# A change to a kernel

A Trainium2 kernel in raw Bass. Each change is traced through the code before it is run; then its result is given, and at the end why.

## The inputs

The reference program's inputs, by name, type and shape:

~~~text
x: float32 [16, 64, 512]
ctx_1024: float32 [16, 1601, 256]
L0_xattn_Wq: float32 [512, 512]
L0_xattn_bq: float32 [512]
L0_xattn_Wk: float32 [256, 512]
L0_xattn_bk: float32 [512]
L0_xattn_Wv: float32 [256, 512]
L0_xattn_bv: float32 [512]
L0_xattn_Wkv_dca: float32 [256, 1024]
L0_xattn_bkv_dca: float32 [1024]
L0_xattn_qn_w: float32 [32]
L0_xattn_qn_b: float32 [32]
L0_xattn_kn_w: float32 [32]
L0_xattn_kn_b: float32 [32]
L0_xattn_kn_dca_w: float32 [32]
L0_xattn_kn_dca_b: float32 [32]
L0_xattn_Wo: float32 [512, 512]
L0_xattn_bo: float32 [512]
L0_attn_q_project: float32 [2048, 512]
L0_attn_k_project: float32 [512, 512]
L0_attn_v_project: float32 [512, 512]
L0_attn_q_bias: float32 [2048]
L0_attn_k_bias: float32 [512]
L0_attn_v_bias: float32 [512]
L0_attn_o_project: float32 [512, 2048]
L0_attn_ln_weight: float32 [512]
L0_ffn_router_w: float32 [8, 512]
L0_ffn_w1: float32 [2048, 512]
L0_ffn_b1: float32 [2048]
L0_ffn_w2: float32 [512, 2048]
L0_ffn_b2: float32 [512]
~~~

## The kernel

This version passes the check below. Parts that the changes do not touch are left out, as marked.

~~~python
from contextlib import ExitStack
import numpy as np
import concourse.bass as bass
from concourse import mybir
F32 = mybir.dt.float32
I32 = mybir.dt.int32
F32R = mybir.dt.float32r
ALU = mybir.AluOpType
ACT = mybir.ActivationFunctionType
AX = mybir.AxisListType
P = 128
B, S, H = 16, 64, 512
# ... lines 13 to 36 left out
KTS = (KTILES + 1) // 2
# ... lines 38 to 54 left out
def stage_a(nc, qT, ident, a):
    with ExitStack() as ctx:
# ... lines 57 to 98 left out
        def _(dve):
            v = nc.vector
            link = chain(dve, s_ch)
            def normalise(hf):
                ts = range(hf * HT, (hf + 1) * HT)
                for t in ts:
                    if t % 2 == 0:
                        dve.wait_ge(s_x[t // 2], 16)
                    link(v.bn_stats(stats[:, t, :], x[:, t, :]))
                for t in ts:
                    link(v.bn_aggr(mv[:, t, :], stats[:, t, :]))
                of = slice(hf * HT, (hf + 1) * HT)
                link(v.tensor_scalar(v1[:, of], mv[:, of, 1], LN_EPS, None, ALU.add))
                rsqrt(link, v, v1[:, of], r1[:, of], t1[:, of])
                for t in ts:
                    v.tensor_scalar(xn[:, t, :], x[:, t, :], mv[:, t, 0:1], r1[:, t:t + 1],
                                    ALU.subtract, ALU.mult).then_inc(xn_ready, 1)
# ... lines 116 to 122 left out
                sqh = sq[:, :, :].rearrange("p t (h d) -> p (t h) d", d=XD)[:, of, :]
                link(v.tensor_reduce(qm[:, of], heads, AX.X, ALU.add))
                link(v.tensor_scalar(qm[:, of], qm[:, of], -1.0 / XD, None, ALU.mult))
                mean = qm[:, of].rearrange("p (n o) -> p n o", o=1).broadcast_to([P, HT * XH, XD])
                v.tensor_tensor(heads, heads, mean, ALU.add).then_inc(q_centred, 1)
                dve.wait_ge(q_squared, hf + 1)
                link(v.tensor_reduce(qv[:, of], sqh, AX.X, ALU.add))
                link(v.tensor_scalar(qv[:, of], qv[:, of], 1.0 / XD, QK_EPS, ALU.mult, ALU.add))
                rsqrt(link, v, qv[:, of], qr[:, of], qt[:, of])
                for t in range(hf * HT, (hf + 1) * HT):
                    ht = q[:, t, :].rearrange("p (h d) -> p h d", d=XD)
                    rt = qr[:, t * XH:(t + 1) * XH].rearrange("p (n o) -> p n o", o=1).broadcast_to([P, XH, XD])
                    v.tensor_tensor(ht, ht, rt, ALU.mult).then_inc(qn_ready, 1)
            normalise(0)
            normalise(1)
            dve.wait_ge(s_w, 80)
            queries(0)
            queries(1)
        @block.scalar
        def _(act):
            def transposed(t):
                act.wait_ge(xT_ready, t + 1)
                if t >= 2:
                    act.wait_ge(q_ready, t - 1)
                nc.scalar.activation(xnT[:, t % 2, :, :].rearrange("p c n -> p (c n)"), ps_t[t % 2][:, :],
                                     ACT.Copy).then_inc(xT_copied, 1)
            def squares(hf):
                act.wait_ge(q_centred, hf + 1)
                of = slice(hf * HT, (hf + 1) * HT)
                nc.scalar.activation(sq[:, of, :], q[:, of, :], ACT.Square).then_inc(q_squared, 1)
            for t in range(TILES):
                transposed(t)
            squares(0)
            act.wait_ge(s_w, 80)
            for t in range(TILES):
                if t == HT:
                    squares(1)
                act.wait_ge(qT_ready, t + 1)
                nc.scalar.activation(qT[:, :, t * P:(t + 1) * P],
                                     ps_t[t % 2][:, :].rearrange("p (g n) -> p g n", n=P), ACT.Identity,
                                     bias=qnb[:, 0:1], scale=qnw[:, 0:1]).then_inc(qT_copied, 1)
        @block.tensor
        def _(pe):
            pe.wait_ge(s_w, 80)
            def project(t):
                pe.wait_ge(xT_copied, t + 1)
                if t >= 4:
                    pe.wait_ge(q_copied, t - 3)
                for c in range(HC):
                    last = nc.tensor.matmul(ps_q[t % 4][:, :], xnT[:, t % 2, c, :], wq[:, c, :],
                                            start=c == 0, stop=c == HC - 1)
                last.then_inc(q_ready, 1)
            for t in range(TILES):
                pe.wait_ge(xn_ready, t + 1)
                if t >= 2:
                    pe.wait_ge(xT_copied, t - 1)
                for c in range(HC):
                    last = nc.tensor.transpose(ps_t[t % 2][:, c * P:(c + 1) * P], xn[:, t, c * P:(c + 1) * P],
                                               ident[:, :])
                last.then_inc(xT_ready, 1)
                if t:
                    project(t - 1)
            project(TILES - 1)
            for t in range(TILES):
                pe.wait_ge(qn_ready, t + 1)
                pe.wait_ge(xT_copied, TILES)
                if t >= 2:
                    pe.wait_ge(qT_copied, t - 1)
                for g in range(HC):
                    last = nc.tensor.transpose(ps_t[t % 2][:, g * P:(g + 1) * P], q[:, t, g * P:(g + 1) * P],
                                               ident[:, :])
                last.then_inc(qT_ready, 1)
def bank_uses(more):
    order = [("V", m) for m in range(KTS)]
    if more:
        order += [("K", m) for m in range(KTS)]
    order += [("P", s) for s in range(AHEAD)]
    for s in range(STEPS):
        if more:
            order += [("T", j) for j in range(KTS) if KEY_STEPS[j] == s]
# ... lines 203 to 209 stand in the diff
        def sb(name, shape, dt=F32):
            return ctx.enter_context(nc.sbuf_tensor(name, shape, dt))
        def sem(name):
            return ctx.enter_context(nc.semaphore(name))
        HW = 8 * XD
        yh, yl = sb("yh", [P, KDC, KCOLS], F32R), sb("yl", [P, KDC, KCOLS], F32R)
        yraw = sb("yraw", [P, 2, KDC, 4 * P])
        yd = sb("yd", [P, KDC, LAST])
        wh, wl = sb("wh", [P, KDC, 2, 2 * HW], F32R), sb("wl", [P, KDC, 2, 2 * HW], F32R)
        wd = sb("w_dca", [P, KDC, 2, 2 * HW])
        bkm = sb("bk_main", [P, 2, HW])
        bkd = sb("bk_dca", [P, 2, HW])
        cols = sb("cols", [P, 12])
        mean_w, mean_b = sb("mean_w", [P, 2 * KDC, 8]), sb("mean_b", [P, 2 * 8])
        Kc = sb("Kc", [P, KTILES, HW])
        Sq = sb("Sq", [P, KTILES, HW])
        Kf = sb("Kf", [P, 2, 2, 2 * P])
        kTh, kTl = sb("kTh", [P, 2, KCOLS], F32R), sb("kTl", [P, 2, KCOLS], F32R)
        Vh, Vl = sb("Vh", [P, KTILES, HW], F32R), sb("Vl", [P, KTILES, HW], F32R)
        qb = sb("qb", [P, 2, 2, P])
        qbh, qbl = sb("qbh", [P, 2, 2, P], F32R), sb("qbl", [P, 2, 2, P], F32R)
        Pr = sb("Pr", [P, PAIRS, KCOLS])
        PTh, PTl = sb("PTh", [P, AHEAD, 4 * P], F32R), sb("PTl", [P, AHEAD, 4 * P], F32R)
        nb = sb("nb", [P, PAIRS, 4])
        nbs = sb("nbs", [P, PAIRS, 2])
        sums = sb("sums", [P, PAIRS, 3])
        linv = sb("linv", [P, PAIRS, 2])
        NV = KTILES * 8
        var, rst, ntmp = sb("var", [P, NV]), sb("rst", [P, NV]), sb("ntmp", [P, NV])
        ps_s = ctx.enter_context(nc.psum_tensor("ps_s", [P, 4, 512], F32))
        ps_w = [ctx.enter_context(nc.psum_tensor(f"ps_w{i}", [P, 512], F32)) for i in range(3)]
        ps_v = ctx.enter_context(nc.psum_tensor("ps_v", [P, 512], F32))
        s_w = sem("b_w")
        s_y = [sem(f"b_y{c}") for c in range(4)]
        s_q = sem("b_q")
        dve_chain = sem("dve_chain")
        centred = sem("centred")
        w_ready, pads_zero, yh_ready, y_split = sem("w_ready"), sem("pads_zero"), sem("yh_ready"), sem("y_split")
        filled, read = [sem(f"filled{i}") for i in range(3)], [sem(f"read{i}") for i in range(3)]
        s_done, bias_ready, exp_done, linv_ready, p_scaled = (
            sem("s_done"), sem("bias_ready"), sem("exp_done"), sem("linv_ready"), sem("p_scaled"))
        vh_ready, kf_ready, kh_ready, kl_ready = sem("vh_ready"), sem("kf_ready"), sem("kh_ready"), sem("kl_ready")
        sq_done, sums_done, var_ready, kn_ready = sem("sq_done"), sem("sums_done"), sem("var_ready"), sem("kn_ready")
        ph_ready, pv_done, ctx_copied, qb_ready = sem("ph_ready"), sem("pv_done"), sem("ctx_copied"), sem("qb_ready")
        Y0 = tuple(range(0, KTILES, 4))
        block = ctx.enter_context(nc.Block())
        def units(body, fori):
            with fori(0, B - 1) as i:
                body(i * 2, 0, True)
                body(i * 2, 1, True)
            body(2 * (B - 1), 0, True)
            body(2 * (B - 1), 1, False)
        FULL, ENDING = bank_uses(True), bank_uses(False)
        IN_SLOT = [len(range(i, len(FULL), 3)) for i in range(3)]
        IN_PROLOGUE = [len(range(i, len(PROLOGUE), 3)) for i in range(3)]
        def use(U, kind, j, more=True):
            if U is None:
                n = PROLOGUE.index((kind, j))
                return n % 3, n // 3
            n = (FULL if more else ENDING).index((kind, j))
            bank = n % 3
            return bank, U * IN_SLOT[bank] + (IN_PROLOGUE[bank] + n // 3)
        def tiles_of(m):
            return range(2 * m, min(2 * m + 2, KTILES))
        def rows_of(t):
            return P if t < KT_FULL else LAST
        @block.sync
        def _(sp):
            wraw = Pr[:, 0:2, :].rearrange("p a n -> p (a n)")[:, 0:4 * 2 * HW]
            sp.dma_start(wraw, a["wm"].rearrange("p c f n -> p (c f n)")).then_inc(s_w, 16)
            for dst, name in ((wd, "wd"), (bkm, "bkm"), (bkd, "bkd"), (cols, "cols")):
                sp.dma_start(dst[tuple([slice(None)] * len(dst.shape))], a[name]).then_inc(s_w, 16)
            def load(c, yb):
                if c < 3:
                    sp.dma_start(yraw[:, c % 2, :, :], yb[:, :, c * 4 * P:(c + 1) * 4 * P]).then_inc(s_y[c], 16)
                else:
                    sp.dma_start(yd[:, :, :], yb[:, :, KT_FULL * P:KCOLS]).then_inc(s_y[c], 16)
            def queries(par, at):
                for i in range(4):
                    r, c = slice(32 * i, 32 * i + 32), slice(64 * (i % 2), 64 * (i % 2) + 64)
# ... lines 290 to 320 left out
        def _(pe):
# ... lines 322 to 348 left out
            def key_transposes(b, n, W, j):
                pe.wait_ge(kn_ready, W * KTS + (j + 1))
# ... lines 351 to 363 left out
            def slot(u0, par, more):
# ... lines 365 to 427 left out
                for s in range(STEPS):
                    weigh(s)
                    for j in range(KTS):
                        if more and KEY_STEPS[j] == s:
# ... lines 432 to 436 left out
        def _(dve):
# ... lines 438 to 476 left out
            def square_sums(W, t0, t1):
                dve.wait_ge(sq_done, W * 2 + (1 if t1 <= CHUNKS[0][1] else 2))
# ... lines 479 to 482 left out
            def root_start(c):
                x, y, t = var[:, columns(c)], rst[:, columns(c)], ntmp[:, columns(c)]
                link(v.tensor_scalar(x, x, 1.0 / XD, QK_EPS, ALU.mult, ALU.add))
                link(v.tensor_scalar(t.bitcast(I32), x.bitcast(I32), 1, None, ALU.logical_shift_right))
                link(v.tensor_scalar(y.bitcast(I32), t.bitcast(I32), -1.0, 1597463007.0, ALU.mult, ALU.add))
            def root_step(c, last):
                x, y, t = var[:, columns(c)], rst[:, columns(c)], ntmp[:, columns(c)]
                link(v.tensor_tensor(t, y, y, ALU.mult))
                link(v.scalar_tensor_tensor(t, t, -0.5, x, ALU.mult, ALU.mult))
                step = v.scalar_tensor_tensor(y, t, 1.5, y, ALU.add, ALU.mult)
                if last:
                    step.then_inc(var_ready, 1)
                else:
                    link(step)
            def keys_high(W, j):
                dve.wait_ge(kf_ready, W * KTS + (j + 1))
                n = 2 * P if j < KTS - 1 else LAST
                v.tensor_copy(kTh[:, :, j * 256:j * 256 + n], Kf[:, j % 2, :, 0:n]).then_inc(kh_ready, 1)
            def queries(W):
                dve.wait_ge(s_q, W * 64 + 64)
# ... lines 503 to 509 left out
            for c in range(2):
                root_start(c)
                for i in range(3):
                    root_step(c, i == 2)
            queries(0)
            for j in range(KTS):
                keys_high(0, j)
            before = made[0]
            def slot(u0, par, more):
                U = u0 + par
                if par == 0:
                    made[0] = 0
                    base[0] = u0 * LINKS + before
                def values_low(m):
                    b, n = use(U, "V", m, more)
                    dve.wait_ge(vh_ready, U * KTS + (m + 1))
                    if m < KTS - 1:
                        v.tensor_tensor(Vl[:, 2 * m:2 * m + 2, :], ps_w[b][:, :].rearrange("p (t n) -> p t n", n=HW),
                                        Vh[:, 2 * m:2 * m + 2, :].bitcast(F32), ALU.subtract).then_inc(read[b], 1)
                    else:
                        for r, c0 in ((slice(0, 64), 0), (slice(64, LAST), HW)):
                            last = v.tensor_tensor(Vl[r, KT_FULL, :], ps_w[b][r, c0:c0 + HW],
                                                   Vh[r, KT_FULL, :].bitcast(F32), ALU.subtract)
                        last.then_inc(read[b], 1)
                def maxima(p):
                    done = lambda part: U * 3 * PAIRS + (3 * p + part)
                    dve.wait_ge(s_done, done(1))
                    v.tensor_reduce(nb[:, p, 0:1], ps_s[:, 0:2, 0:SCH], AX.XY, ALU.max, negate=True)
                    dve.wait_ge(s_done, done(2))
                    link(v.tensor_reduce(nb[:, p, 1:2], ps_s[:, 2, 0:SCH], AX.X, ALU.max, negate=True))
                    v.tensor_tensor(nb[:, p, 0:1], nb[:, p, 0:1], nb[:, p, 1:2], ALU.min)
                    dve.wait_ge(s_done, done(3))
                    v.tensor_reduce(nb[:, p, 2:3], ps_s[:, 3, 0:MAIN3], AX.X, ALU.max, negate=True)
                    link(v.tensor_reduce(nb[:, p, 3:4], ps_s[:, 3, DCA_AT - 3 * SCH:SCH], AX.X, ALU.max,
                                         negate=True))
                    v.tensor_scalar(nbs[:, p, 0:1], nb[:, p, 0:1], nb[:, p, 2:3], XSCALE, ALU.min, ALU.mult)
                    v.tensor_scalar(nbs[:, p, 1:2], nb[:, p, 3:4], XSCALE, None,
                                    ALU.mult).then_inc(bias_ready, 1)
                def inverse(p):
                    dve.wait_ge(exp_done, U * 8 + (2 * p + 4))
                    link(v.tensor_tensor(sums[:, p, 0:1], sums[:, p, 0:1], sums[:, p, 2:3], ALU.add))
                    v.reciprocal(linv[:, p, :], sums[:, p, 0:2]).then_inc(linv_ready, 1)
                def keys(m):
                    if more:
                        key_bias(*use(U, "K", m), 1 - par, m)
                def low(s):
                    b, _ = use(U, "P", s, more)
                    dve.wait_ge(ph_ready, U * STEPS + (s + 1))
                    n, c1 = (P, 512) if s % KTS < KTS - 1 else (LAST, 256)
                    v.tensor_tensor(PTl[0:n, s % AHEAD, 0:c1], ps_w[b][0:n, 0:c1],
                                    PTh[0:n, s % AHEAD, 0:c1].bitcast(F32), ALU.subtract).then_inc(read[b], 1)
                def context(g):
                    dve.wait_ge(pv_done, U * 2 + (g + 1))
                    gg = 2 * par + g
                    for i in range(4):
                        r = slice(32 * i, 32 * i + 32)
                        last = v.tensor_scalar(up[r, gg, bass.ds(u0 * 32, S)], ps_v[r, 64 * i:64 * i + 64],
                                               cols[r, 4 + gg:5 + gg], cols[r, 8 + gg:9 + gg], ALU.add, ALU.add)
                    last.then_inc(ctx_copied, 1)
                for m in range(0, 3):
                    values_low(m)
                maxima(0)
                for m in range(3, KTS):
                    values_low(m)
                inverse(0)
                maxima(1)
                for m in range(0, 3):
                    keys(m)
                inverse(1)
                maxima(2)
                keys(3)
                keys(4)
                keys(5)
                inverse(2)
                maxima(3)
                keys(6)
                low(0)
                if more:
                    square_sums(U + 1, 0, 4)
                low(1)
                if more:
                    square_sums(U + 1, 4, 8)
                low(2)
                if more:
                    root_start(0)
                inverse(3)
                low(3)
                if more:
                    root_step(0, False)
                if more:
                    root_step(0, False)
                low(4)
                if more:
                    root_step(0, True)
                low(5)
                low(6)
# ... lines 606 to 620 stand in the diff
                    while more and high < KTS and KEY_STEPS[high] + AHEAD <= s + 0:
                        keys_high(U + 1, high)
# ... lines 623 to 628 stand in the diff
                        keys_high(U + 1, j)
                context(1)
                if more:
                    assert made[0] == (par + 1) * LINKS, made
            LINKS = 3 * PAIRS + 3 + 2 * (3 + 8) + 1
            units(slot, dve.Fori)
        @block.scalar
        def _(act):
            s_ = nc.scalar
            def y_high(c, batch):
                act.wait_ge(s_y[c], batch * 16 + 16)
                src = yraw[:, c % 2, :, :] if c < 3 else yd[:, :, :]
                s_.activation(yh[:, :, Y0[c] * P:min((Y0[c] + 4) * P, KCOLS)], src, ACT.Copy).then_inc(yh_ready, 1)
            def squares(W, c, b, n):
                t0, t1 = CHUNKS[c]
                act.wait_ge(read[b], n + 1)
                s_.activation(Sq[:, t0:t1, :], Kc[:, t0:t1, :], ACT.Square).then_inc(sq_done, 1)
            def keys_out(b, n, W, j):
                act.wait_ge(filled[b], n + 1)
                if not (isinstance(W, int) and W == 0 and j < 2):
                    act.wait_ge(kl_ready, W * KTS + (j - 1))
                src = ps_w[b][:, :].rearrange("p (g n) -> p g n", g=2)
                if j < KTS - 1:
                    s_.activation(Kf[:, j % 2, :, :], src, ACT.Identity, scale=cols[:, 0:1],
                                  bias=cols[:, 1:2]).then_inc(kf_ready, 1)
                else:
                    s_.activation(Kf[:, j % 2, :, 0:64], src[:, :, 0:64], ACT.Identity, scale=cols[:, 0:1],
                                  bias=cols[:, 1:2])
                    s_.activation(Kf[:, j % 2, :, 64:LAST], src[:, :, 64:LAST], ACT.Identity, scale=cols[:, 2:3],
                                  bias=cols[:, 3:4]).then_inc(kf_ready, 1)
                act.wait_ge(kf_ready, W * KTS + (j + 1))
                act.sem_inc(read[b], 1)
            for c in range(4):
                y_high(c, 0)
            act.wait_ge(w_ready, 1)
            squares(0, 0, *use(None, "K", 3))
            squares(0, 1, *use(None, "K", KTS - 1))
            for j in range(KTS):
                keys_out(*use(None, "T", j), 0, j)
            s_.activation(sums[:, 0, :], nb[:, 0, 0:3], ACT.Copy).then_inc(exp_done, 2)
            def slot(u0, par, more):
                U = u0 + par
                def values(m):
                    b, n = use(U, "V", m, more)
                    act.wait_ge(filled[b], n + 1)
                    if m < KTS - 1:
                        s_.activation(Vh[:, 2 * m:2 * m + 2, :], ps_w[b][:, :].rearrange("p (t n) -> p t n", n=HW),
                                      ACT.Copy).then_inc(vh_ready, 1)
                    else:
                        s_.activation(Vh[0:64, KT_FULL, :], ps_w[b][0:64, 0:HW], ACT.Copy)
                        s_.activation(Vh[64:LAST, KT_FULL, :], ps_w[b][64:LAST, HW:2 * HW],
                                      ACT.Copy).then_inc(vh_ready, 1)
                def next_y(c):
                    if par == 1 and more:
                        y_high(c, u0 // 2 + 1)
                def exps(p):
                    act.wait_ge(bias_ready, U * PAIRS + (p + 1))
                    s_.activation(Pr[:, p, 0:3 * SCH].rearrange("p (c n) -> p c n", n=SCH), ps_s[:, 0:3, 0:SCH],
                                  ACT.Exp, bias=nbs[:, p, 0:1], scale=XSCALE, accum_out=sums[:, p, 0:1]).then_inc(exp_done, 1)
                    s_.activation(Pr[:, p, 3 * SCH:MAIN], ps_s[:, 3, 0:MAIN3], ACT.Exp, bias=nbs[:, p, 0:1],
                                  scale=XSCALE, accum_out=sums[:, p, 2:3])
                    s_.activation(Pr[:, p, DCA_AT:KCOLS], ps_s[:, 3, DCA_AT - 3 * SCH:SCH], ACT.Exp,
                                  bias=nbs[:, p, 1:2], scale=XSCALE, accum_out=sums[:, p, 1:2]).then_inc(exp_done, 1)
                def high(s):
                    b, n = use(U, "P", s, more)
                    act.wait_ge(filled[b], n + 1)
                    r, c1 = (P, 512) if s % KTS < KTS - 1 else (LAST, 256)
                    s_.activation(PTh[0:r, s % AHEAD, 0:c1], ps_w[b][0:r, 0:c1], ACT.Copy).then_inc(ph_ready, 1)
                values(0)
                values(1)
                next_y(0)
                values(2)
                values(3)
                exps(0)
                next_y(1)
                values(4)
                values(5)
                values(6)
                next_y(2)
                exps(1)
                next_y(3)
                exps(2)
                if more:
                    squares(U + 1, 0, *use(U, "K", 3))
                high(0)
                high(1)
                exps(3)
                if more:
                    squares(U + 1, 1, *use(U, "K", KTS - 1))
                high(2)
                high(3)
                out = 0
                for s in range(4, STEPS + 3):
                    while more and out < KTS and KEY_STEPS[out] + AHEAD <= s:
                        keys_out(*use(U, "T", out), U + 1, out)
                        out += 1
                    if s < STEPS:
                        high(s)
            units(slot, act.Fori)
        @block.gpsimd
        def _(pool):
            g_ = nc.gpsimd
            def y_low(c, batch4):
                pool.wait_ge(yh_ready, batch4 + (c + 1))
                src = yraw[:, c % 2, :, :] if c < 3 else yd[:, :, :]
                at = slice(Y0[c] * P, min((Y0[c] + 4) * P, KCOLS))
                g_.tensor_tensor(yl[:, :, at], src, yh[:, :, at].bitcast(F32), ALU.subtract).then_inc(y_split, 1)
            def normalise(W, j):
                for c in range(2):
                    if 2 * j == CHUNKS[c][0]:
                        pool.wait_ge(var_ready, W * 2 + (c + 1))
                n = len(tiles_of(j))
                kh = Kc[:, 2 * j:2 * j + n, :].rearrange("p t (h d) -> p (t h) d", d=XD)
                rr = rst[:, 16 * j:(2 * j + n) * 8].rearrange("p (h o) -> p h o", o=1)
                g_.tensor_tensor(kh, kh, rr.broadcast_to([P, n * 8, XD]), ALU.mult).then_inc(kn_ready, 1)
            def keys_low(W, j):
                pool.wait_ge(kh_ready, W * KTS + (j + 1))
                n = 2 * P if j < KTS - 1 else LAST
                at = slice(j * 256, j * 256 + n)
                g_.tensor_tensor(kTl[:, :, at], Kf[:, j % 2, :, 0:n], kTh[:, :, at].bitcast(F32),
                                 ALU.subtract).then_inc(kl_ready, 1)
# ... lines 750 to 759 stand in the diff
            def slot(u0, par, more):
                U = u0 + par
                def next_y(c):
                    if par == 1 and more:
                        y_low(c, u0 * 2 + 4)
                def scale(p):
                    pool.wait_ge(linv_ready, U * PAIRS + (p + 1))
                    g_.tensor_tensor(Pr[:, p, DCA_AT:KCOLS], Pr[:, p, DCA_AT:KCOLS],
                                     linv[:, p, 1:2].broadcast_to([P, DCA]), ALU.mult)
                    g_.tensor_scalar(Pr[:, p, 0:MAIN], Pr[:, p, 0:MAIN], linv[:, p, 0:1], 1.0,
                                     ALU.mult, ALU.mult).then_inc(p_scaled, 1)
                next_y(0)
                next_y(1)
                scale(0)
                next_y(2)
                next_y(3)
                scale(1)
                scale(2)
                scale(3)
                if more:
                    norm_and_low(U + 1)
            units(slot, pool.Fori)
def stage_c_norms(nc, x, ctxT, hT, hTh, hTl, wqk, s_wqk, ident, a):
    with ExitStack() as ctx:
        def sb(name, shape):
            return ctx.enter_context(nc.sbuf_tensor(name, shape, F32))
        def sem(name):
            return ctx.enter_context(nc.semaphore(name))
        wo = sb("wo", [P, HC, H])
        bo = sb("bo", [P, H])
        lnw = sb("lnw", [P, H])
        h = sb("h", [P, TILES, H])
        hs = sb("hs", [P, H])
        stats = sb("stats_c", [P, TILES, 6])
        mv = sb("mv_c", [P, TILES, 2])
        v1, r1, t1 = sb("v1_c", [P, TILES]), sb("r1_c", [P, TILES]), sb("t1_c", [P, TILES])
        ss, r2 = sb("ss_c", [P, TILES]), sb("r2_c", [P, TILES])
        ps_o = [ctx.enter_context(nc.psum_tensor(f"c_o{i}", [P, H], F32)) for i in range(4)]
        ps_t = [ctx.enter_context(nc.psum_tensor(f"c_t{i}", [P, H], F32)) for i in range(2)]
        s_wo, s_x, s_ch = sem("c_wo"), [sem(f"c_x{i}") for i in range(2)], sem("c_chain")
        xb_ready, o_done, o_added, h_ready, sq_done = (
            sem("xb_ready"), sem("o_done"), sem("o_added"), sem("h_ready"), sem("c_sq"))
        hn_ready, hT_done, hTh_ready, hTl_ready = sem("hn_ready"), sem("hT_done"), sem("hTh_ready"), sem("hTl_ready")
        block = ctx.enter_context(nc.Block())
        HT = TILES // 2
        @block.sync
        def _(sp):
            sp.dma_start(wo[:, :, :], a["wo"]).then_inc(s_wo, 16)
            sp.dma_start(bo[:, :], a["bo"]).then_inc(s_x[0], 16)
            sp.dma_start(x[:, 0:HT, :], a["x"][:, 0:HT, :]).then_inc(s_x[0], 16)
            sp.dma_start(x[:, HT:TILES, :], a["x"][:, HT:TILES, :]).then_inc(s_x[1], 16)
            sp.dma_start(lnw[:, :], a["lnw"]).then_inc(s_x[1], 16)
            for i in range(2):
                sp.dma_start(wqk[:, i, :, :], a["wqk"][:, :, 4 * i * D:4 * (i + 1) * D]).then_inc(s_wqk[i], 16)
        @block.tensor
        def _(pe):
            pe.wait_ge(s_wo, 16)
            for t in range(TILES):
                if t >= 4:
                    pe.wait_ge(o_added, t - 3)
                for g in range(HC):
                    last = nc.tensor.matmul(ps_o[t % 4][:, :], ctxT[:, g, t * P:(t + 1) * P], wo[:, g, :],
                                            start=g == 0, stop=g == HC - 1)
                last.then_inc(o_done, 1)
            for t in range(TILES):
                pe.wait_ge(hn_ready, t + 1)
                if t >= 2:
                    pe.wait_ge(hTl_ready, t - 1)
                for c in range(HC):
                    last = nc.tensor.transpose(ps_t[t % 2][:, c * P:(c + 1) * P], h[:, t, c * P:(c + 1) * P],
                                               ident[:, :])
                last.then_inc(hT_done, 1)
        @block.vector
        def _(dve):
            v = nc.vector
            link = chain(dve, s_ch)
            def of(hf):
                return slice(hf * HT, (hf + 1) * HT)
            def bias(hf):
                dve.wait_ge(s_x[hf], 32)
# ... lines 840 to 864 left out
            def low(t):
                dve.wait_ge(hTh_ready, t + 1)
                at = slice(t * P, (t + 1) * P)
                v.tensor_tensor(hTl[:, :, at], ps_t[t % 2][:, :].rearrange("p (c n) -> p c n", n=P),
                                hTh[:, :, at].bitcast(F32), ALU.subtract).then_inc(hTl_ready, 1)
# ... lines 870 to 874 left out
            for t in range(HT):
                low(t)
            rms(1)
            for t in range(HT, TILES):
                low(t)
# ... lines 880 to 1195 left out
def stage_d(nc, x, xT, mv, ident, a, out):
    with ExitStack() as ctx:
# ... lines 1198 to 1261 left out
        def _(dve):
# ... lines 1263 to 1266 left out
            def low(t):
                dve.wait_ge(xTh_ready, t + 1)
                at = slice(t * P, (t + 1) * P)
                v.tensor_tensor(xTl[:, :, at], ps_t[t % 2][:, :].rearrange("p (c n) -> p c n", n=P),
                                xTh[:, :, at].bitcast(F32), ALU.subtract).then_inc(xTl_ready, 1)
            for t in range(TILES):
# ... lines 1273 to 1276 left out
                if t:
                    low(t - 1)
            low(TILES - 1)
# ... lines 1280 to 1520 left out
~~~

## The check

Each version is built for the chip and then run in the instruction-level simulator with its race detector on. The run must end, and the outputs must be finite and agree with the reference within bounds. A version can fail by a data race, a semaphore race, a deadlock, NaN or inf, wrong values, a read of memory that it has not written, or a refusal by the build. The simulator fills memory that was never written with NaN and refuses most reads of bytes that still belong to an earlier tile. The race detector takes semaphore waits and drains, with what follows from them, as order. Queue order serves between TensorE's matmuls and transposes, except in the row-tile case below; on another engine it does not order a compute instruction's write after an earlier compute instruction's read, whatever the distance. It also counts as data races, when nothing orders them, two engines on one PSUM bank and 32-partition quadrant, reads included; two matmuls from different row tiles of one tiling mode into one bank and quadrant; and two Pool instructions in which different Q7 cores both read or both write the same 16 partitions, the cores being counted from each operand's start partition. A wait on an engine's compute instruction covers its earlier compute instructions. Most reads of SBUF or PSUM bytes last written under another tensor's name are refused, padding included.

## Change 1, to the kernel above

~~~diff
--- before.py
+++ after.py
@@ -203,7 +203,7 @@
         if s + AHEAD < STEPS:
             order.append(("P", s + AHEAD))
     return order
-KEY_STEPS = (6, 6, 7, 8, 10, 11, 12)
+KEY_STEPS = (6, 6, 7, 8, 11, 12, 13)
 PROLOGUE = [("K", m) for m in range(KTS)] + [("T", j) for j in range(KTS)]
 def stage_b(nc, up, ident, a):
     with ExitStack() as ctx:
@@ -606,15 +606,7 @@
                 if more:
                     square_sums(U + 1, 8, 13)
                 low(7)
-                if more:
-                    root_start(1)
-                if more:
-                    root_step(1, False)
                 low(8)
-                if more:
-                    root_step(1, False)
-                if more:
-                    root_step(1, True)
                 context(0)
                 high = 0
                 for s in range(9, STEPS + 1):
@@ -623,6 +615,10 @@
                         high += 1
                     if s < STEPS:
                         low(s)
+                    if more and s == 9:
+                        root_start(1)
+                    if more and s in (10, 11, 12):
+                        root_step(1, s == 12)
                 if more:
                     queries(U + 1)
                     for j in range(high, KTS):
@@ -750,10 +746,12 @@
             def norm_and_low(W):
                 for j in range(4):
                     normalise(W, j)
-                for j in range(KTS):
+                for j in range(3):
                     keys_low(W, j)
-                    if j + 4 < KTS:
-                        normalise(W, j + 4)
+                for j in range(4, KTS):
+                    normalise(W, j)
+                for j in range(3, KTS):
+                    keys_low(W, j)
             for c in range(4):
                 y_low(c, 0)
             norm_and_low(0)
~~~

### Trace

1. Hunks in order.
 - `KEY_STEPS` goes from (6, 6, 7, 8, 10, 11, 12) to (6, 6, 7, 8, 11, 12, 13). This moves key transposes T4 to T6 in PE order, and T4 in the `ps_w` bank numbering.
 - Vector `slot`: `root_start(1)` and its three `root_step(1, …)` leave the stretch around `low(7)` and `low(8)`. They touch `var`, `rst`, `ntmp`, `var_ready` and the link chain.
 - Vector loop: `root_start(1)` follows `low(9)`, and the steps follow `low(10)`, `low(11)`, `low(12)`.
 - Pool `norm_and_low`: the order becomes normalise 0-3, keys_low 0-2, normalise 4-6, keys_low 3-6. It touches `Kc`, `rst`, `Kf`, `kTl`, `kn_ready` and `kl_ready`.

2. Constants. The assignments of `STEPS`, `AHEAD` and `CHUNKS` are left out. KTS is 7, since `KEY_STEPS` has seven entries and is indexed by `range(KTS)`. `high(s)` uses `s % KTS`, and `context(g)` for g = 0, 1 gives two passes, so STEPS = 14. The DVE loop starts at 9 with the first key at step 6, and the ACT loop ends at STEPS + 2 = 16; both fit AHEAD = 3. The calls `square_sums(…, 4, 8)` and `(…, 8, 13)` put the chunk edge at tile 8, so `normalise(4)` is the one that waits for `var_ready` at W*2 + 2.

3. Bank numbering with more=True. V is n = 0-6, K 7-13, P0-P2 14-16, P3-P8 17-22. Step 6 gives T0 = 23, T1 = 24, P9 = 25. Step 7: T2 = 26, P10 = 27. Step 8: T3 = 28, P11 = 29. P12 = 30, P13 = 31, T4 = 32, T5 = 33, T6 = 34. The total is 35, so IN_SLOT stays 12, 12, 11. T4 moves to bank 2 and P13 to bank 1. PE, ACT and DVE take banks from `use`, and the printed PE loop selects by `KEY_STEPS[j] == s`, so they agree.

4. Does ACT still reach every key? Its loop is `range(4, STEPS + 3)`, last s = 16. `keys_out` 4, 5, 6 need s of at least 14, 15, 16, so `keys_out(6)` falls on the last trip exactly. On DVE, s = 14 issues `keys_high(4)`, leaving high = 5; after `queries` come 5 and 6. All seven are issued on both.

5. Could T4 wait for ever on the late `var_ready`? T4 at PE step 11 waits `kn_ready` for normalise(4). That waits var_ready, which comes from `root_step(1, True)` after `low(12)` at s = 12. `low(12)` needs `high(12)`, which needs P12, placed at step 9 before T4. ACT before `high(12)` passes keys_out 0-3 only (9, 9, 10, 11 are due). DVE before `low(12)` issues keys_high 0-3 only. Nothing there needs T4, so no cycle appears.

6. Bank waits along that path: P12 (bank 0) follows P10, freed by `low(10)`. DVE reaches that after `keys_high(2)`, hence after `keys_out(2)`, whose T2 is at step 7. P13 (bank 1) follows T3, freed by ACT at s = 11 after `high(10)`; P10 was filled at step 7. P11 (bank 2) follows T2. T4 follows P11, T5 follows P12, T6 follows P13, each freed by a `low` that precedes its need. The next slot's V0, V1, V2 follow T5, T6, T4. The `read[b]` increments alternate between ACT and DVE, but each later fill waits the earlier read, so they stay ordered.

7. Pool order. Can keys_low(2) before normalise(4) stall? It waits `kh_ready` at W*7 + 3, from `keys_high(2)` at s = 10, which needs T2, hence normalise(2), already done. In the other direction `keys_out(5)` waits `kl_ready` at W*7 + 4, keys_low(3), now behind normalise(6); those need only var_ready. `keys_out(6)` waits keys_low(4), which needs `keys_high(4)` at s = 14, before queries. keys_low(6) follows `keys_high(6)`. The stall does not occur. Both counts still rise in j order, so `W * KTS + (j + 1)` names the right tile.

8. Prologue, W = 0. DVE finishes both roots before `keys_high(0)`, so var_ready is 2 early. keys_low(2) needs keys_high(2), T2 and kl_ready at 1, all served by normalise 0-3 and keys_low(0). T4 then waits normalise(4), which follows. It finishes in order.

9. `Kf` has two slots. `keys_out(j)` overwrites slot j % 2 after keys_low(j - 2), and keys_low(j - 2) itself waited for keys_high(j - 2), so both readers are done. `Kc` written by normalise(j) reaches the transpose through kn_ready.

10. Does DVE overwrite `rst` chunk 1 while Pool still reads the previous key set? In the earlier slot `keys_high(6)` waits `kf_ready`, which follows T6, which waits kn_ready of normalise(6). DVE therefore passes those reads before the next slot begins. Within the sequence, each root_start instruction and each intermediate step goes through `link`; the last carries var_ready. The interleaved `low` and `keys_high` use other buffers. The Trainium skill warns that the DVE drain does not protect a same-engine read after write; the links supply that wait.

11. Link count: root_start gives 3; steps False, False, True give 3 + 3 + 2 = 8. s in (10, 11, 12) yields three steps, last at 12. The assertion against LINKS = … 2 * (3 + 8) … still holds. `square_sums(U + 1, 8, 13)` stays ahead of root_start(1); its body is left out.

12. `context(0)` now comes straight after `low(8)` and waits pv_done of the first pass. P8 is placed at step 5, and the first pass ends with weigh(6), so it is reachable without chunk 1. PTh slot 0, rewritten by `high(12)`, waits for P12, issued after weigh(9). The Trainium skill says matmuls complete in program order, so weigh(9) has read it.

13. Forecast: no cycle, unordered reuse or miscount was found. The riskiest place is T4 waiting on the late root; P12 at step 9, ahead of T4, closes it. Remaining doubt lies in the left-out PE and SP lines.

Verdict before the run: it passes the check (chance of passing: 88 in 100).

### Result

The version passed the check.

## Why change 1 passed

A near version deadlocked:

~~~text
DeadlockException: Deadlock detected!
simulate(): machine quiescent with 20 timeline(s) still parked — deadlock:
  Core 0: DVE waits for ACT, ACT waits for PL, PL waits for DVE.
  The program has branches, so an instruction said to be still to come may never run.
  Core 0: DVE is stuck at I-3062 (TensorCopy, kernel.py:500): kf_ready (Sem140) is 10 and must 
~~~

From that version to this one:

~~~diff
--- before.py
+++ after.py
@@ -204,5 +204,5 @@
             order.append(("P", s + AHEAD))
     return order
-KEY_STEPS = (6, 6, 7, 9, 12, 13, 13)
+KEY_STEPS = (6, 6, 7, 8, 11, 12, 13)
 PROLOGUE = [("K", m) for m in range(KTS)] + [("T", j) for j in range(KTS)]
 def stage_b(nc, up, ident, a):
@@ -591,7 +591,7 @@
                     square_sums(U + 1, 4, 8)
                 low(2)
+                if more:
+                    root_start(0)
                 inverse(3)
-                if more:
-                    root_start(0)
                 low(3)
                 if more:
@@ -604,8 +604,8 @@
                 low(5)
                 low(6)
+                if more:
+                    square_sums(U + 1, 8, 13)
                 low(7)
                 low(8)
-                if more:
-                    square_sums(U + 1, 8, 13)
                 context(0)
                 high = 0
@@ -747,8 +747,10 @@
                 for j in range(4):
                     normalise(W, j)
-                for j in range(KTS):
+                for j in range(3):
                     keys_low(W, j)
-                    if j + 4 < KTS:
-                        normalise(W, j + 4)
+                for j in range(4, KTS):
+                    normalise(W, j)
+                for j in range(3, KTS):
+                    keys_low(W, j)
             for c in range(4):
                 y_low(c, 0)
~~~

The place where it could most easily have broken is the Pool order. The change finishes root chunk 1 only in the `low` loop, at `root_step(1, s == 12)` after `low(12)`, and `normalise(4)` waits for it through `var_ready`. Before that, at s = 11 (8 + 3, taking `AHEAD` as 3), DVE issues `keys_high(3)`, which needs `keys_out(3)`. ACT's `act.wait_ge(kl_ready, W * KTS + (j - 1))` then needs `keys_low(1)`. The new `for j in range(3): keys_low(W, j)` puts `keys_low(1)` ahead of `normalise(4)`, so Pool can serve it. `keys_out(4)` needs `keys_low(2)`, also ahead.

The near version kept `keys_low(W, j)` followed by `normalise(W, j + 4)`, so `normalise(4)` stood before `keys_low(1)`. Its message has DVE stuck at a TensorCopy with `kf_ready` at 10 = 7 + 3, which is `keys_high(3)` for W = 1 (it needs 11; the message is cut off there). With 9 in `KEY_STEPS` that falls at s = 12, before the last root step. ACT waits for Pool's `keys_low(1)`, Pool waits at `normalise(4)`, and DVE's root lies behind its own wait. The last two waits are read from the code; the message names only the engines. The rule, that each queue issues in order, comes from the code and the Trainium skill's PSUM page. The new `KEY_STEPS` with the old Pool order is not run; by the code it would stall at s = 11.

On a chip. No chip run of this version is shown, and a pass in the simulator leaves that open.

The trace in hindsight. The result is right, but the trace passed by the deciding wait. Step 7 tests Pool in both directions yet takes `keys_low(2)`, `keys_out(5)` and `keys_out(6)`; it omits `keys_out(3)` waiting for `keys_low(1)`, the wait in the near version's cycle. Its "now behind normalise(6)" describes no change: the old Pool order also ran `keys_low(3)` after `normalise(6)`, and only `keys_low(1)` and `keys_low(2)` moved ahead of a `normalise`.

Step 13's "riskiest place is T4 waiting on the late root" is false: T4 is not in that cycle.

Step 6's "alternate between ACT and DVE" is false: in bank 0, uses 27 (P10) and 30 (P12) are both freed by DVE's `low`.

Step 9's "after keys_low(j - 2)" fails at j = 0: the wait, W*7 - 1, covers the earlier `keys_low(5)`, while slot 0 was last read by `keys_low(6)`. `kn_ready` before T0 covers that one.

Steps 2 and 12 rest on left-out `STEPS`, `AHEAD` and PE lines.

To carry over. When a producer is moved later on one in-order queue, list every wait that queue meets before it, and check on the other queues that no instruction serving those waits stands behind a consumer of the moved result.
